# A change to a kernel

A Trainium2 kernel in raw Bass. Each change is traced through the code before it is run; then its result is given, and at the end why.

## The inputs

From the reference program:

~~~python
kernel_name = 'mk_dlrm_tower_d1_rec_r8_8725f2'
~~~

The reference program's inputs, by name, type and shape:

~~~text
dense_ctx: float32 [1024, 16]
ids: int32 [1024, 32]
tbl_0: float32 [1250, 16]
tbl_1: float32 [1000, 16]
tbl_2: float32 [1000, 16]
tbl_3: float32 [1000, 16]
tbl_4: float32 [125000, 16]
tbl_5: float32 [1250, 16]
tbl_6: float32 [12500, 16]
tbl_7: float32 [1000, 16]
tbl_8: float32 [1000, 16]
tbl_9: float32 [12500, 16]
tbl_10: float32 [1000, 16]
tbl_11: float32 [12500, 16]
tbl_12: float32 [12500, 16]
tbl_13: float32 [12500, 16]
tbl_14: float32 [1000, 16]
tbl_15: float32 [1250, 16]
tbl_16: float32 [1000, 16]
tbl_17: float32 [125000, 16]
tbl_18: float32 [1250, 16]
tbl_19: float32 [1000, 16]
tbl_20: float32 [12500, 16]
tbl_21: float32 [12500, 16]
tbl_22: float32 [12500, 16]
tbl_23: float32 [1250, 16]
tbl_24: float32 [125000, 16]
tbl_25: float32 [1000, 16]
tbl_26: float32 [125000, 16]
tbl_27: float32 [1000, 16]
tbl_28: float32 [12500, 16]
tbl_29: float32 [125000, 16]
tbl_30: float32 [1250, 16]
tbl_31: float32 [1000, 16]
W_top1: float32 [208, 512]
b_top1: float32 [512]
W_top2: float32 [512, 256]
b_top2: float32 [256]
W_top3: float32 [256, 1]
L0_rec_W0: float32 [32, 32, 64]
L0_rec_W1: float32 [32, 64, 64]
L0_rec_W2: float32 [32, 64, 64]
~~~

## The kernel

This version passes the check below.

~~~python
from contextlib import ExitStack
import numpy as np
import concourse.bass as bass
from concourse import mybir
F32 = mybir.dt.float32
I32 = mybir.dt.int32
U32 = mybir.dt.uint32
ALU = mybir.AluOpType
ACT = mybir.ActivationFunctionType
AX_X = mybir.AxisListType.X
P = 128
FIELDS = 32
DIM = 16
BATCH = 1024
MAPS = 64
SAMPLES = 64
COLS = SAMPLES * DIM
HALF = 512
SH = SAMPLES // 2
STREAMS = BATCH // SAMPLES
TB = 2 * SAMPLES
TILES = BATCH // TB
GROUPS = P // FIELDS
GATHERS = SAMPLES // GROUPS
ROWS = 2 * FIELDS
NCH = FIELDS * MAPS // P
BASES = [1, 5, 9, 13, 0, 2, 3, 4, 6, 7, 8, 10, 11, 12, 14, 15]
L0CH = 4
H1, H2 = 512, 256
DENSE = 16
ZD_ROWS = MAPS + DENSE
Y_ROW = 96
ZD_BUFS = 3
ZG_BUFS = 4
DMA_RING = 8192
CHUNKS = {(0, 0): [(4, 0)], (0, 1): [(4, 0), (10, 2)], (0, 2): [(12, 4)],
          (1, 0): [(4, 0)], (1, 1): [(14, 2)], (1, 2): [(4, 1), (8, 3)]}
CHUNKS_AT = {(0, 1): [(14, 2)], (0, 2): [(6, 1), (8, 1)], (1, 1): [(12, 4)], (STREAMS - 1, 2): [(12, 4)]}
ORDER = [(0, 0, 0), (0, 1, 0), (1, 0, 0), (0, 2, 0), (1, 1, 0), (0, 2, 1)]
for _t in range(1, TILES):
    ORDER += [(2 * _t - 1, 2, 0), (2 * _t, 0, 0), (2 * _t - 1, 2, 1), (2 * _t, 1, 0), (2 * _t + 1, 0, 0),
              (2 * _t, 1, 1), (2 * _t + 1, 1, 0), (2 * _t, 2, 0)]
ORDER += [(STREAMS - 1, 2, 0)]
SUMS_AFTER = [5, 5, 4]
GATHERS_FIRST = 24
GATHERS_EARLY = 8
GATHERS_AFTER = {(0, 1, 1): [3, 3], (1, 1, 0): [3, 3], (0, 2, 0): [3, 3, 2, 2], (1, 2, 0): [3], (1, 2, 1): [2, 2, 3]}
GATHERS_AFTER_AT = {(0, 1, 0): [3, 5], (0, 2, 0): [3], (1, 1, 0): [3, 3, 3, 3], (0, 2, 1): [3],
                    (STREAMS - 1, 2, 0): [0, 0, 0, 0]}
def chunks(stream, layer):
    return CHUNKS_AT.get((stream, layer), CHUNKS[stream % 2, layer])
class Plan:
    def __init__(self):
        self.dve, self.pool, self.merged = [], [], []
        nd = ng = 0
        for stream, layer, part in ORDER:
            parts = chunks(stream, layer)
            first = sum(map(sum, parts[:part]))
            split = first + parts[part][0]
            n = split + parts[part][1]
            dve = [("dve", nd + i, j, min(2, split - j)) for i, j in enumerate(range(first, split, 2))]
            pool = [("pool", ng + i, j, 1) for i, j in enumerate(range(split, n))]
            merged, taken = [], 0
            for i, item in enumerate(dve):
                merged.append(item)
                while taken < len(pool) and (taken + 1) * len(dve) <= (i + 1) * (len(pool) + 1):
                    merged.append(pool[taken])
                    taken += 1
            self.dve.append(dve)
            self.pool.append(pool)
            self.merged.append(merged + pool[taken:])
            nd += len(dve)
            ng += len(pool)
PLAN = Plan()
def last_part(q):
    stream, layer, part = ORDER[q]
    return part == len(chunks(stream, layer)) - 1
def end_of(stream, layer):
    return ORDER.index((stream, layer, len(chunks(stream, layer)) - 1))
def phases_to(stream, layer):
    return sum(last_part(q) for q in range(end_of(stream, layer) + 1))
def phase_before(stream, layer):
    if layer > 0:
        return stream, layer - 1
    return (stream - 2, 2) if stream > 1 else None
def sums_at():
    items = [(q, x) for q in range(len(ORDER)) for x in range(len(PLAN.dve[q]))]
    at = {}
    for q, (_, layer, _) in enumerate(ORDER):
        if last_part(q):
            i = items.index((q, len(PLAN.dve[q]) - 1)) + SUMS_AFTER[layer]
            at[q] = items[i] if i < len(items) else None
    return at
def evacuations(stream, layer):
    return sum(last_part(q) and ORDER[q][1] < 2 for q in range(end_of(stream, layer) + 1))
def build_cin_tower(nc, ids, dense_t, tables, w0a, w0b, w12, wtop1, btop1, wtop2, btop2, wtop3, eye, out):
    with ExitStack() as ctx:
        def sb(name, shape, dt=F32):
            return ctx.enter_context(nc.sbuf_tensor(name, shape, dt))
        def psum(name, shape):
            return ctx.enter_context(nc.psum_tensor(name, shape, F32))
        def sem(name):
            return ctx.enter_context(nc.semaphore(name))
        rolled = sb("rolled", [P, 2, NCH, COLS])
        zd = sb("zd", [P, ZD_BUFS, 2, COLS])
        zg = sb("zg", [P, ZG_BUFS, COLS])
        xk_sb = sb("xk_sb", [P, 2, COLS])
        base = sb("base", [P, COLS])
        relu_ab = sb("relu_ab", [P, 2, HALF])
        emb = sb("emb", [P, 2, GATHERS * DIM])
        ids_sb = sb("ids_sb", [P, 1 + STREAMS * GATHERS], I32)
        index = sb("index", [P, STREAMS * GATHERS], I32)
        w0 = sb("w0", [P, L0CH + 1, MAPS])
        w12_sb = sb("w12_sb", [P, 2, NCH, MAPS])
        wt1a = sb("wt1a", [P, H1])
        wt1b = sb("wt1b", [ZD_ROWS, H1])
        wt2 = sb("wt2", [P, H1 // P, H2])
        wt3 = sb("wt3", [P, H2 // P])
        bt1 = sb("bt1", [P, H1 // P])
        bt2 = sb("bt2", [P, H2 // P])
        eye_sb = sb("eye_sb", [P, P])
        zpart = sb("zpart", [P, 2, 3, 2, SH])
        z01 = sb("z01", [P, TB])
        z2d_y = sb("z2d_y", [P, BATCH])
        h1 = sb("h1", [P, H1 // P, TB])
        h2 = sb("h2", [P, H2 // P, TB])
        z2d, y_sb = z2d_y[0:ZD_ROWS, :], z2d_y[Y_ROW:Y_ROW + 1, :]
        w0rev = zg[:, 0, 0:L0CH * MAPS].rearrange("p (j k) -> p j k", k=MAPS)
        acc = psum("acc", [P, 2, HALF])
        xk_ps = psum("xk_ps", [P, 2, COLS])
        stage = psum("stage", [P, HALF])
        mlp = psum("mlp", [P, HALF])
        scratch = nc.dram_tensor("x0_scratch", [STREAMS, ROWS, COLS], F32, kind="Internal").ap()
        first_ids_in = sem("first_ids_in")
        later_ids_in = sem("later_ids_in")
        first_index = sem("first_index")
        later_index = sem("later_index")
        w0_in = sem("w0_in")
        w0_ready = sem("w0_ready")
        const_in = sem("const_in")
        const_count = 16 * 10
        gathered = [sem("gathered_a"), sem("gathered_b")]
        scratch_in = [sem("scratch_a_in"), sem("scratch_b_in")]
        base_in = sem("base_in")
        rolled_in = [[sem(f"rolled_{'ab'[s]}{j}_in") for j in range(NCH)] for s in range(2)]
        base_ps = sem("base_ps")
        squares_ready = sem("squares_ready")
        zd_ready = sem("zd_ready")
        zd_used = sem("zd_used")
        zg_ready = sem("zg_ready")
        zg_used = sem("zg_used")
        xk_ps_ready = sem("xk_ps_ready")
        xk_sb_ready = sem("xk_sb_ready")
        relu_ready = sem("relu_ready")
        reduced = sem("reduced")
        zsum_done = sem("zsum_done")
        zsum_sb = sem("zsum_sb")
        h1_done = sem("h1_done")
        h1_sb = sem("h1_sb")
        h2_done = sem("h2_done")
        h2_sb = sem("h2_sb")
        y_done = sem("y_done")
        y_ready = sem("y_ready")
        last_z01_done = sem("last_z01_done")
        last_z01_sb = sem("last_z01_sb")
        last_z2_done = sem("last_z2_done")
        last_z2_sb = sem("last_z2_sb")
        last_h1_done = sem("last_h1_done")
        last_h1_sb = sem("last_h1_sb")
        last_h2_done = sem("last_h2_done")
        last_h2_sb = sem("last_h2_sb")
        out_done = sem("out_done")
        block = ctx.enter_context(nc.Block())
        def repeated(x, w):
            return bass.AP(x.tensor, x.offset, [x.ap[0], [0, w], x.ap[-1]])
        def by_half(x):
            return x.rearrange("p (s h b) -> p s h b", s=2, h=2)
        last_h1_bank = [xk_ps[:, 0, 0:TB], xk_ps[:, 0, HALF:HALF + TB], stage[:, 0:TB], acc[:, 0, 0:TB]]
        last_h2_bank = [mlp[:, 0:TB], acc[:, 1, 0:TB]]
        last_y_bank = xk_ps[0:1, 0, 0:TB]
        @block.sync
        def _(sp):
            def store_scratch(i):
                sp.wait_ge(gathered[i % 2], 16 * GATHERS * (i // 2 + 1))
                for copy in range(2):
                    sp.dma_start(scratch[i, copy * FIELDS:(copy + 1) * FIELDS, :].rearrange(
                        "f (g c) -> (f g) c", g=GROUPS), emb[:, i % 2, :]).then_inc(scratch_in[i % 2], 16)
            def rows_from(first, i, step):
                return bass.AP(scratch.tensor, scratch.offset + (i * ROWS + first) * COLS,
                               [[COLS, FIELDS], [step * COLS, GROUPS], [1, COLS]])
            def load_stream(i):
                s = i % 2
                sp.wait_ge(scratch_in[s], 32 * (i // 2 + 1))
                if i > 0:
                    sp.wait_ge(base_ps, 2 * i)
                    sp.wait_ge(squares_ready, i)
                sp.dma_start(base[:, :], rows_from(0, i, 0)).then_inc(base_in, 16)
                user = (i - 2, 2) if i > 1 else (i, 1)
                for who, n, first, w in [x for q in range(len(ORDER)) if ORDER[q][:2] == user
                                         for x in PLAN.merged[q]]:
                    if i > 1:
                        sp.wait_ge(zd_ready if who == "dve" else zg_ready, n + 1)
                    for j in range(first, first + w):
                        sp.dma_start(rolled[:, s, j, :], rows_from(BASES[j], i, 1)).then_inc(rolled_in[s][j], 16)
            sp.dma_start(ids_sb[:, 0:1 + GATHERS], ids[:, 0:1 + GATHERS]).then_inc(first_ids_in, 16)
            sp.dma_start(ids_sb[:, 1 + GATHERS:], ids[:, 1 + GATHERS:]).then_inc(later_ids_in, 16)
            sp.dma_start(w0[:, :, :], w0a).then_inc(w0_in, 16)
            sp.dma_start(w0rev, w0b).then_inc(w0_in, 16)
            sp.dma_start(w12_sb[:, 0, :, :], w12[0]).then_inc(const_in, 16)
            sp.dma_start(w12_sb[:, 1, :, :], w12[1]).then_inc(const_in, 16)
            sp.dma_start(eye_sb[:, :], eye).then_inc(const_in, 16)
            sp.dma_start(wt1a[:, :], wtop1[0:P, :]).then_inc(const_in, 16)
            sp.dma_start(wt1b[:, :], wtop1[P:P + ZD_ROWS, :]).then_inc(const_in, 16)
            sp.dma_start(wt2[:, :, :], wtop2.rearrange("(c p) n -> p c n", p=P)).then_inc(const_in, 16)
            sp.dma_start(wt3[:, :], wtop3).then_inc(const_in, 16)
            sp.dma_start(bt1[:, :], btop1).then_inc(const_in, 16)
            sp.dma_start(bt2[:, :], btop2).then_inc(const_in, 16)
            sp.dma_start(z2d[MAPS:ZD_ROWS, :], dense_t).then_inc(const_in, 16)
            for i in range(STREAMS):
                store_scratch(i)
                load_stream(i)
            sp.wait_ge(y_ready, TILES)
            sp.dma_start(out.rearrange("b o -> o b"), y_sb[:, :]).then_inc(out_done, 16)
            sp.wait_ge(out_done, 16)
        @block.gpsimd
        def _(pool):
            def gather(g):
                i, c = g // GATHERS, g % GATHERS
                if c == 0:
                    if i == 1:
                        pool.wait_ge(later_index, 1)
                    if i > 1:
                        pool.wait_ge(scratch_in[i % 2], 32 * (i // 2))
                pool.indirect_dma_start(emb[:, i % 2, c * DIM:(c + 1) * DIM], None, tables,
                                        bass.IndirectOffsetOnAxis(index[:, g:g + 1].bitcast(U32), 0)
                                        ).then_inc(gathered[i % 2], 16)
            def product(q, n, j):
                stream, layer, _ = ORDER[q]
                s = stream % 2
                if n >= ZG_BUFS:
                    pool.wait_ge(zg_used, n - ZG_BUFS + 1)
                if layer == 1:
                    pool.wait_ge(rolled_in[s][j], 16 * (stream // 2 + 1))
                nc.gpsimd.tensor_tensor(zg[:, n % ZG_BUFS, :], rolled[:, s, j, :], xk_sb[:, s, :],
                                        ALU.mult).then_inc(zg_ready, 1)
            total = STREAMS * GATHERS
            pool.wait_ge(first_index, 1)
            done = 0
            def gathers(n):
                nonlocal done
                for g in range(done, min(total, done + n)):
                    gather(g)
                    done = g + 1
            gathers(GATHERS_FIRST)
            pool.wait_ge(zd_ready, len(PLAN.dve[0]))
            gathers(GATHERS_EARLY)
            for q, (stream, layer, part) in enumerate(ORDER):
                if PLAN.pool[q]:
                    pool.wait_ge(xk_sb_ready, 4 * evacuations(*phase_before(stream, layer)))
                for x, (_, n, j, _) in enumerate(PLAN.pool[q]):
                    product(q, n, j)
                    gathers(GATHERS_AFTER_AT.get(ORDER[q], GATHERS_AFTER.get((stream % 2, layer, part)))[x])
        @block.vector
        def _(dve):
            dve.wait_ge(first_ids_in, 16)
            nc.vector.tensor_tensor(index[:, 0:GATHERS], ids_sb[:, 1:1 + GATHERS],
                                    ids_sb[:, 0:1].to_broadcast([P, GATHERS]), ALU.add).then_inc(first_index, 1)
            dve.wait_ge(later_ids_in, 16)
            nc.vector.tensor_tensor(index[:, GATHERS:], ids_sb[:, 1 + GATHERS:],
                                    ids_sb[:, 0:1].to_broadcast([P, (STREAMS - 1) * GATHERS]),
                                    ALU.add).then_inc(later_index, 1)
            dve.wait_ge(w0_in, 32)
            nc.vector.tensor_tensor(w0[:, 0:L0CH, :], w0[:, 0:L0CH, :], w0rev,
                                    ALU.add).then_inc(w0_ready, 1)
            def reduce_d(q):
                stream, layer, _ = ORDER[q]
                s, t = stream % 2, stream // 2
                if layer == 0 and s == 0 and t > 1:
                    dve.wait_ge(zsum_done, t - 1)
                dve.wait_ge(relu_ready, phases_to(stream, layer))
                nc.vector.tensor_reduce(zpart[:, t % 2, layer, s, :],
                                        relu_ab[:, s, :].rearrange("p (b d) -> p b d", d=DIM),
                                        AX_X, ALU.add).then_inc(reduced, 1)
            sums = sums_at()
            for q, (stream, layer, _) in enumerate(ORDER):
                s = stream % 2
                if layer == 0:
                    dve.wait_ge(base_ps, 2 * (stream + 1))
                else:
                    dve.wait_ge(xk_ps_ready, 4 * evacuations(*phase_before(stream, layer)))
                for x, (_, n, j, w) in enumerate(PLAN.dve[q]):
                    if n >= ZD_BUFS:
                        dve.wait_ge(zd_used, n - ZD_BUFS + 1)
                    for c in range(j, j + w):
                        if layer == 0 or (layer == 1 and c >= L0CH):
                            dve.wait_ge(rolled_in[s][c], 16 * (stream // 2 + 1))
                    nc.vector.tensor_tensor(zd[:, n % ZD_BUFS, 0:w, :], rolled[:, s, j:j + w, :],
                                            repeated(xk_ps[:, s, :], w), ALU.mult).then_inc(zd_ready, 1)
                    for r in sums:
                        if sums[r] == (q, x):
                            reduce_d(r)
            for r in sums:
                if sums[r] is None:
                    reduce_d(r)
        @block.scalar
        def _(act):
            def base_to_ps(i):
                s = i % 2
                if i > 1:
                    act.wait_ge(zd_ready, PLAN.dve[end_of(i - 2, 2)][-1][1] + 1)
                act.wait_ge(base_in, 16 * (i + 1))
                for h in range(2):
                    nc.scalar.copy(xk_ps[:, s, h * HALF:(h + 1) * HALF],
                                   base[:, h * HALF:(h + 1) * HALF]).then_inc(base_ps, 1)
            def squares(i):
                nc.scalar.activation(xk_sb[:, i % 2, :], base[:, :], ACT.Square).then_inc(squares_ready, 1)
            def evacuate(stream, layer):
                s = stream % 2
                who, n, _, _ = PLAN.merged[end_of(stream, layer)][-1]
                act.wait_ge(zd_used if who == "dve" else zg_used, n + 1)
                if layer < 2:
                    for dst, ready in ((xk_ps, xk_ps_ready), (xk_sb, xk_sb_ready)):
                        for h in range(2):
                            for copy in range(2):
                                nc.scalar.activation(
                                    dst[copy * MAPS:(copy + 1) * MAPS, s, h * HALF:(h + 1) * HALF],
                                    acc[h * MAPS:(h + 1) * MAPS, s, :], ACT.Relu).then_inc(ready, 1)
                before = phase_before(stream, layer)
                if before is not None:
                    act.wait_ge(reduced, phases_to(*before))
                nc.scalar.activation(relu_ab[:, s, :], acc[:, s, :], ACT.Relu).then_inc(relu_ready, 1)
            def zsum_to_sb(m):
                act.wait_ge(zsum_done, m + 1)
                nc.scalar.copy(z01[:, :], mlp[:, 0:TB]).then_inc(zsum_sb, 1)
                nc.scalar.copy(z2d[0:MAPS, m * TB:(m + 1) * TB], mlp[0:MAPS, TB:2 * TB]).then_inc(zsum_sb, 1)
            def h1_to_sb(m):
                act.wait_ge(h1_done, m + 1)
                for c in range(H1 // P):
                    nc.scalar.activation(h1[:, c, :], mlp[:, c * TB:(c + 1) * TB], ACT.Relu,
                                         bias=bt1[:, c:c + 1]).then_inc(h1_sb, 1)
            def h2_to_sb(m):
                act.wait_ge(h2_done, m + 1)
                for c in range(H2 // P):
                    nc.scalar.activation(h2[:, c, :], mlp[:, c * TB:(c + 1) * TB], ACT.Relu,
                                         bias=bt2[:, c:c + 1]).then_inc(h2_sb, 1)
            def y_to_sb(m):
                act.wait_ge(y_done, m + 1)
                nc.scalar.copy(y_sb[:, m * TB:(m + 1) * TB], mlp[0:1, 0:TB]).then_inc(y_ready, 1)
            base_to_ps(0)
            squares(0)
            evacuate(0, 0)
            base_to_ps(1)
            evacuate(0, 1)
            squares(1)
            evacuate(1, 0)
            evacuate(1, 1)
            act.wait_ge(const_in, const_count)
            for t in range(1, TILES):
                a, b, m = 2 * t, 2 * t + 1, t - 1
                base_to_ps(a)
                evacuate(a - 2, 2)
                squares(a)
                evacuate(a, 0)
                base_to_ps(b)
                evacuate(b - 2, 2)
                squares(b)
                evacuate(b, 0)
                zsum_to_sb(m)
                evacuate(a, 1)
                h1_to_sb(m)
                evacuate(b, 1)
                h2_to_sb(m)
                y_to_sb(m)
            evacuate(STREAMS - 2, 2)
            evacuate(STREAMS - 1, 2)
            act.wait_ge(last_z01_done, 1)
            nc.scalar.copy(z01[:, :], stage[:, 0:TB]).then_inc(last_z01_sb, 1)
            m = TILES - 1
            act.wait_ge(last_z2_done, 1)
            nc.scalar.copy(z2d[0:MAPS, m * TB:], mlp[0:MAPS, TB:2 * TB]).then_inc(last_z2_sb, 1)
            for c in range(H1 // P):
                act.wait_ge(last_h1_done, c + 1)
                nc.scalar.activation(h1[:, c, :], last_h1_bank[c], ACT.Relu, bias=bt1[:, c:c + 1]
                                     ).then_inc(last_h1_sb, 1)
            for c in range(H2 // P):
                act.wait_ge(last_h2_done, c + 1)
                nc.scalar.activation(h2[:, c, :], last_h2_bank[c], ACT.Relu, bias=bt2[:, c:c + 1]
                                     ).then_inc(last_h2_sb, 1)
            act.wait_ge(y_done, TILES)
            nc.scalar.copy(y_sb[:, m * TB:], last_y_bank).then_inc(y_ready, 1)
        @block.tensor
        def _(pe):
            def phase(q, **between):
                stream, layer, part = ORDER[q]
                s = stream % 2
                merged = PLAN.merged[q]
                before = phase_before(stream, layer)
                if before is not None and part == 0:
                    pe.wait_ge(relu_ready, phases_to(*before))
                for i, (who, n, j, w) in enumerate(merged):
                    pe.wait_ge(zd_ready if who == "dve" else zg_ready, n + 1)
                    for c in range(w):
                        weights = w0[:, j + c, :] if layer == 0 else w12_sb[:, layer - 1, j + c, :]
                        z = zd[:, n % ZD_BUFS, c, :] if who == "dve" else zg[:, n % ZG_BUFS, :]
                        for h in range(2):
                            end = nc.tensor.matmul(acc[h * MAPS:(h + 1) * MAPS, s, :], weights,
                                                   z[:, h * HALF:(h + 1) * HALF],
                                                   start=(j + c == 0),
                                                   stop=(i == len(merged) - 1 and c == w - 1
                                                         and last_part(q)))
                    end.then_inc(zd_used if who == "dve" else zg_used, 1)
                    if layer == 0 and i == 0:
                        pe.wait_ge(squares_ready, stream + 1)
                        for h in range(2):
                            nc.tensor.matmul(acc[h * MAPS:(h + 1) * MAPS, s, :], w0[:, L0CH, :],
                                             xk_sb[:, s, h * HALF:(h + 1) * HALF], start=False, stop=False)
                    if "early" in between and i == 0:
                        between["early"]()
                    if "late" in between and i == len(merged) * 2 // 3:
                        between["late"]()
            def half_sums(m, dst, layer):
                for h in range(2):
                    end = nc.tensor.matmul(by_half(dst)[:, :, h, :], eye_sb[:, h * MAPS:(h + 1) * MAPS],
                                           zpart[:, m % 2, layer, :, :], start=True, stop=True)
                return end
            def zsum(m):
                pe.wait_ge(reduced, phases_to(2 * m + 1, 2))
                if m > 0:
                    pe.wait_ge(y_ready, m)
                half_sums(m, mlp[0:MAPS, 0:TB], 0)
                half_sums(m, mlp[MAPS:P, 0:TB], 1)
                half_sums(m, mlp[0:MAPS, TB:2 * TB], 2).then_inc(zsum_done, 1)
            def mlp1(m):
                pe.wait_ge(zsum_sb, 2 * (m + 1))
                for c in range(H1 // P):
                    dst = mlp[:, c * TB:(c + 1) * TB]
                    nc.tensor.matmul(dst, wt1a[:, c * P:(c + 1) * P], z01[:, :], start=True, stop=False)
                    end = nc.tensor.matmul(dst, wt1b[:, c * P:(c + 1) * P], z2d[:, m * TB:(m + 1) * TB],
                                           start=False, stop=True)
                end.then_inc(h1_done, 1)
            def mlp2(m):
                pe.wait_ge(h1_sb, 4 * (m + 1))
                for c in range(H2 // P):
                    for k in range(H1 // P):
                        end = nc.tensor.matmul(mlp[:, c * TB:(c + 1) * TB], wt2[:, k, c * P:(c + 1) * P],
                                               h1[:, k, :], start=(k == 0), stop=(k == H1 // P - 1))
                end.then_inc(h2_done, 1)
            def mlp3(m):
                pe.wait_ge(h2_sb, 2 * (m + 1))
                for k in range(H2 // P):
                    end = nc.tensor.matmul(mlp[0:1, 0:TB], wt3[:, k:k + 1], h2[:, k, :],
                                           start=(k == 0), stop=(k == H2 // P - 1))
                end.then_inc(y_done, 1)
            pe.wait_ge(w0_ready, 1)
            pe.wait_ge(const_in, const_count)
            def last_sums():
                pe.wait_ge(reduced, phases_to(STREAMS - 1, 1))
                half_sums(TILES - 1, stage[0:MAPS, 0:TB], 0)
                half_sums(TILES - 1, stage[MAPS:P, 0:TB], 1).then_inc(last_z01_done, 1)
            for q in range(6):
                phase(q)
            for m in range(TILES - 1):
                q = 6 + 8 * m
                for x in range(5):
                    phase(q + x)
                phase(q + 5, late=lambda: zsum(m))
                phase(q + 6, late=lambda: mlp1(m))
                phase(q + 7, early=lambda: mlp2(m), late=lambda: mlp3(m))
            phase(len(ORDER) - 1, late=last_sums)
            m = TILES - 1
            pe.wait_ge(last_z01_sb, 1)
            pe.wait_ge(relu_ready, phases_to(STREAMS - 2, 2))
            for c in range(H1 // P):
                nc.tensor.matmul(last_h1_bank[c], wt1a[:, c * P:(c + 1) * P], z01[:, :], start=True, stop=False)
            pe.wait_ge(y_ready, m)
            pe.wait_ge(reduced, phases_to(STREAMS - 1, 2))
            half_sums(m, mlp[0:MAPS, TB:2 * TB], 2).then_inc(last_z2_done, 1)
            pe.wait_ge(last_z2_sb, 1)
            for c in range(H1 // P):
                nc.tensor.matmul(last_h1_bank[c], wt1b[:, c * P:(c + 1) * P], z2d[:, m * TB:],
                                 start=False, stop=True).then_inc(last_h1_done, 1)
            for k in range(H1 // P):
                pe.wait_ge(last_h1_sb, k + 1)
                for c in range(H2 // P):
                    end = nc.tensor.matmul(last_h2_bank[c], wt2[:, k, c * P:(c + 1) * P], h1[:, k, :],
                                           start=(k == 0), stop=(k == H1 // P - 1))
                    if k == H1 // P - 1:
                        end.then_inc(last_h2_done, 1)
            for k in range(H2 // P):
                pe.wait_ge(last_h2_sb, k + 1)
                end = nc.tensor.matmul(last_y_bank, wt3[:, k:k + 1], h2[:, k, :],
                                       start=(k == 0), stop=(k == H2 // P - 1))
            end.then_inc(y_done, 1)
def layout(inputs):
    p = np.arange(P)
    base = np.array(BASES)
    m = (base[:, None] + p[None, :] % 4 + p[None, :] // 4) % FIELDS
    h = np.broadcast_to(p % MAPS, m.shape)
    w12 = np.stack([np.asarray(inputs[f"L0_rec_W{n}"])[m, h].transpose(1, 0, 2) for n in (1, 2)])
    W0 = np.asarray(inputs["L0_rec_W0"])
    h0 = np.broadcast_to(p // 4, m.shape)
    w0a = np.zeros((P, L0CH + 1, MAPS), np.float32)
    w0a[:, 0:L0CH] = W0[m, h0].transpose(1, 0, 2)[:, 0:L0CH]
    w0a[0:P:4, L0CH] = W0[np.arange(FIELDS), np.arange(FIELDS)]
    w0b = np.array(W0[h0, m].transpose(1, 0, 2)[:, 0:L0CH])
    w0b[3:P:4, L0CH - 1] = 0.0
    tables = [np.asarray(inputs[f"tbl_{f}"]) for f in range(FIELDS)]
    first = np.concatenate([[0], np.cumsum([len(x) for x in tables])[:-1]]).astype(np.int32)
    ids = np.asarray(inputs["ids"]).reshape(STREAMS, GROUPS, GATHERS, FIELDS).transpose(3, 1, 0, 2)
    ids = np.concatenate([np.repeat(first, GROUPS)[:, None], ids.reshape(P, STREAMS * GATHERS)], axis=1)
    return {
        "ids": ids.astype(np.int32),
        "dense_t": np.asarray(inputs["dense_ctx"]).T,
        "tables": np.concatenate(tables),
        "w0a": w0a, "w0b": w0b, "w12": w12,
        "wtop1": np.asarray(inputs["W_top1"]), "btop1": np.asarray(inputs["b_top1"]).reshape(-1, P).T,
        "wtop2": np.asarray(inputs["W_top2"]), "btop2": np.asarray(inputs["b_top2"]).reshape(-1, P).T,
        "wtop3": np.asarray(inputs["W_top3"]).reshape(-1, P).T,
        "eye": np.eye(P, dtype=np.float32),
    }
def kernel(**inputs):
    from concourse import bacc
    from concourse.bass_utils import run_bass_kernel_spmd
    arrays = {f"{k}_in": np.ascontiguousarray(v) for k, v in layout(inputs).items()}
    nc = bacc.Bacc("TRN2", target_bir_lowering=False, num_devices=1,
                   dynamic_dma_scratch_size=DMA_RING)
    aps = {k[:-3]: nc.dram_tensor(k, v.shape, mybir.dt.from_np(v.dtype), kind="ExternalInput").ap()
           for k, v in arrays.items()}
    out = nc.dram_tensor("y_out", (BATCH, 1), F32, kind="ExternalOutput").ap()
    build_cin_tower(nc, out=out, **aps)
    r = run_bass_kernel_spmd(nc, [arrays], core_ids=[0])
    return r.results[0]["y_out"]
~~~

## The check

Each version is built for the chip and then run in the instruction-level simulator with its race detector on. The run must end, and the outputs must be finite and agree with the reference within bounds. A version can fail by a data race, a semaphore race, a deadlock, NaN or inf, wrong values, a read of memory that it has not written, or a refusal by the build. The simulator fills memory that was never written with NaN and refuses most reads of bytes that still belong to an earlier tile.

## Change 1, to the kernel above

~~~diff
--- before.py
+++ after.py
@@ -35,7 +35,7 @@
 DMA_RING = 8192
 CHUNKS = {(0, 0): [(4, 0)], (0, 1): [(4, 0), (10, 2)], (0, 2): [(12, 4)],
           (1, 0): [(4, 0)], (1, 1): [(14, 2)], (1, 2): [(4, 1), (8, 3)]}
-CHUNKS_AT = {(0, 1): [(14, 2)], (0, 2): [(6, 1), (8, 1)], (1, 1): [(12, 4)], (STREAMS - 1, 2): [(12, 4)]}
+CHUNKS_AT = {(0, 1): [(14, 2)], (0, 2): [(6, 1), (8, 1)], (STREAMS - 1, 2): [(12, 4)]}
 ORDER = [(0, 0, 0), (0, 1, 0), (1, 0, 0), (0, 2, 0), (1, 1, 0), (0, 2, 1)]
 for _t in range(1, TILES):
     ORDER += [(2 * _t - 1, 2, 0), (2 * _t, 0, 0), (2 * _t - 1, 2, 1), (2 * _t, 1, 0), (2 * _t + 1, 0, 0),
@@ -45,8 +45,9 @@
 GATHERS_FIRST = 24
 GATHERS_EARLY = 8
 GATHERS_AFTER = {(0, 1, 1): [3, 3], (1, 1, 0): [3, 3], (0, 2, 0): [3, 3, 2, 2], (1, 2, 0): [3], (1, 2, 1): [2, 2, 3]}
-GATHERS_AFTER_AT = {(0, 1, 0): [3, 5], (0, 2, 0): [3], (1, 1, 0): [3, 3, 3, 3], (0, 2, 1): [3],
+GATHERS_AFTER_AT = {(0, 1, 0): [4, 6], (0, 2, 0): [3], (1, 1, 0): [3, 4], (0, 2, 1): [4],
                     (STREAMS - 1, 2, 0): [0, 0, 0, 0]}
+GATHERS_MORE = {(2 * t, 1, 1): 3 for t in range(1, 6)}
 def chunks(stream, layer):
     return CHUNKS_AT.get((stream, layer), CHUNKS[stream % 2, layer])
 class Plan:
@@ -260,6 +261,7 @@
                 for x, (_, n, j, _) in enumerate(PLAN.pool[q]):
                     product(q, n, j)
                     gathers(GATHERS_AFTER_AT.get(ORDER[q], GATHERS_AFTER.get((stream % 2, layer, part)))[x])
+                gathers(GATHERS_MORE.get(ORDER[q], 0))
         @block.vector
         def _(dve):
             dve.wait_ge(first_ids_in, 16)
@@ -350,8 +352,8 @@
             squares(0)
             evacuate(0, 0)
             base_to_ps(1)
+            squares(1)
             evacuate(0, 1)
-            squares(1)
             evacuate(1, 0)
             evacuate(1, 1)
             act.wait_ge(const_in, const_count)
@@ -366,11 +368,11 @@
                 squares(b)
                 evacuate(b, 0)
                 zsum_to_sb(m)
+                h1_to_sb(m)
                 evacuate(a, 1)
-                h1_to_sb(m)
-                evacuate(b, 1)
                 h2_to_sb(m)
                 y_to_sb(m)
+                evacuate(b, 1)
             evacuate(STREAMS - 2, 2)
             evacuate(STREAMS - 1, 2)
             act.wait_ge(last_z01_done, 1)
@@ -390,7 +392,7 @@
             nc.scalar.copy(y_sb[:, m * TB:], last_y_bank).then_inc(y_ready, 1)
         @block.tensor
         def _(pe):
-            def phase(q, **between):
+            def phase(q, between={}):
                 stream, layer, part = ORDER[q]
                 s = stream % 2
                 merged = PLAN.merged[q]
@@ -414,10 +416,8 @@
                         for h in range(2):
                             nc.tensor.matmul(acc[h * MAPS:(h + 1) * MAPS, s, :], w0[:, L0CH, :],
                                              xk_sb[:, s, h * HALF:(h + 1) * HALF], start=False, stop=False)
-                    if "early" in between and i == 0:
-                        between["early"]()
-                    if "late" in between and i == len(merged) * 2 // 3:
-                        between["late"]()
+                    if i in between:
+                        between[i]()
             def half_sums(m, dst, layer):
                 for h in range(2):
                     end = nc.tensor.matmul(by_half(dst)[:, :, h, :], eye_sb[:, h * MAPS:(h + 1) * MAPS],
@@ -463,10 +463,10 @@
                 q = 6 + 8 * m
                 for x in range(5):
                     phase(q + x)
-                phase(q + 5, late=lambda: zsum(m))
-                phase(q + 6, late=lambda: mlp1(m))
-                phase(q + 7, early=lambda: mlp2(m), late=lambda: mlp3(m))
-            phase(len(ORDER) - 1, late=last_sums)
+                phase(q + 5, {0: lambda: zsum(m), 4: lambda: mlp1(m)})
+                phase(q + 6, {2: lambda: mlp2(m), 6: lambda: mlp3(m)})
+                phase(q + 7)
+            phase(len(ORDER) - 1, {10: last_sums})
             m = TILES - 1
             pe.wait_ge(last_z01_sb, 1)
             pe.wait_ge(relu_ready, phases_to(STREAMS - 2, 2))
~~~

### Trace

1. The diff, in order.
- `CHUNKS_AT` loses `(1, 1)`, so stream 1 layer 1 becomes `(14, 2)`: 7 DVE items and 2 Pool items.
- `GATHERS_AFTER_AT` gets new counts, and `GATHERS_MORE` adds 3 gathers after `(2t,1,1)` for t = 1 to 5. Touched: `emb`, `gathered`, `scratch_in`.
- ScalarE: `squares(1)` moves above `evacuate(0, 1)`. Touched: `xk_sb[:,1]`, `base`, `squares_ready`.
- ScalarE loop: `h1_to_sb(m)` goes above `evacuate(a, 1)`, and `evacuate(b, 1)` goes below `y_to_sb(m)`. Touched: `mlp`, `h1`, `h2`, `relu_ready`.
- TensorE: `phase` takes a dict keyed by item index. zsum and mlp1 sit in phase q+5, mlp2 and mlp3 in q+6, `last_sums` at key 10 of the final phase.

2. List lengths and the gather total. Pool items of (0,1,0) are 2 with `[4, 6]`; (0,2,0) has 1 with `[3]`; (1,1,0) has 2 with `[3, 4]`; (0,2,1) has 1 with `[4]`. Every list matches its item count. The total starts at 24+8 = 32, then 42, 45, 52, 56. Each t adds 3+7+6+6+10 = 32, plus 3 for t ≤ 5. After t = 5 it is 56+175 = 231, and in t = 6 it reaches the needed 256. All 256 gathers are issued.

3. Can Pool now block by gathering too early? Gather g = 16i waits `scratch_in[i % 2] >= 32 * (i // 2)`, so SP must have stored stream i-2, hence passed `load_stream(i-3)`, which waits for all products of (i-5, 2) and for `squares_ready` i-3.
- i = 5, g = 80: falls in (3,1,0). Products of (0,2) are past.
- i = 9, g = 144: the count before (6,1,1) is 136, after its two items 142, and the extra 3 cover 144. Needs (4,2), issued in t = 2, and squares(5), also t = 2.
- i = 15, g = 240: falls in (11,2,1), 234 to 241. Needs (10,2), issued in t = 5, and squares(11).
None depends on a later Pool instruction. `emb` reuse is held by the full scratch count for that slot.

4. Can Pool gather too late? Stream 2t layer 0 needs 32t+16 gathers before Pool stops at (2t,1,1). At t = 1 that is 48 against 66; at t = 7 all 256 are done. Stream 2t+1 needs 32t+32: at t = 1, 64 against 75. No hang here.

5. `squares(1)` early. It writes `xk_sb[:,1]`, first used by stream 1, and reads `base` after `base_to_ps(1)` waited `base_in >= 32`. SP reloads `base` for stream 2 only after `base_ps >= 4` and `squares_ready >= 2`. This closes.

6. Relative order of evacuations on ScalarE. `relu_ready` is compared with `phases_to`, which counts by `ORDER`. Layer ends in a trip of `ORDER` are (a,0), (b-2,2), (b,0), (a,1), (b,1); the new ScalarE body evacuates in that same order. The counts still name the same phases.

7. Does the moved MLP work cycle? Phase q+5 has `(10, 2)`: 5+2 = 7 items, so keys 0 and 4 exist. zsum at i=0 waits `reduced` for (b-2,2). Its reduction comes 4 DVE items after the end of q+2, at the last item of q+4, before q+5. ScalarE runs `zsum_to_sb` after `evacuate(b, 0)`, whose matmuls are in q+4. mlp1 at i=4 needs `zsum_sb`, and ScalarE then waits `h1_done`, incremented before q+5 ends. `evacuate(a, 1)` follows.
Phase q+6 has 7+2 = 9 items, so keys 2 and 6 exist. mlp2 waits `h1_sb`, already produced; mlp3 waits `h2_sb`, after `evacuate(a, 1)`, which needs only q+5's end. DVE item 4 of q+6 is followed by the reduction of (a,1), also satisfied. No cycle.

8. Bank `mlp`: could TensorE write while ScalarE reads? zsum waits `y_ready`, mlp1 waits `zsum_sb`, mlp2 waits `h1_sb`, mlp3 waits `h2_sb`. Each write follows the completed copies, as the PSUM page of the Trainium skill requires per bank and quadrant.

9. Final phase: `phase(len(ORDER) - 1, {10: last_sums})`. Does item 10 exist? `ORDER[-1]` is (15, 2, 0). `CHUNKS_AT[(STREAMS - 1, 2)]` is still `[(12, 4)]`. In `Plan`, first = 0, split = 12, n = 16. DVE items come from `range(0, 12, 2)`: 0, 2, 4, 6, 8, 10, six items of width 2. Pool items come from `range(12, 16)`: four. `merged` holds 10 items in all.
`for i, (who, n, j, w) in enumerate(merged)` gives i = 0 to 9, and the call is guarded by `if i in between`. Key 10 is never reached. The old position was 10*2//3 = 6, which was reached.

10. Consequence. `last_sums` is called nowhere else, and it holds the only `.then_inc(last_z01_done, 1)`. ScalarE, after `evacuate(STREAMS - 1, 2)`, runs `act.wait_ge(last_z01_done, 1)` with the value 0. TensorE runs `pe.wait_ge(last_z01_sb, 1)`, whose only increment sits behind that ScalarE wait. SP then waits `y_ready >= 8`, which stays at 7. Nothing else increments these semaphores, so all three engines wait for ever.

11. Weighing. The gather counts, the ScalarE order and the shared `mlp` bank close, and no earlier race was found. The missing call at key 10 stops every schedule at the tail, before the last-tile banks are touched. The forecast is a deadlock with ScalarE on `last_z01_done` and TensorE on `last_z01_sb`.

Verdict before the run: it deadlocks (chance of passing: 3 in 100).

### Result

The version deadlocked.

~~~text
DeadlockException: Deadlock detected!
simulate(): machine quiescent with 14 timeline(s) still parked — deadlock:
  Core 0: ACT is stuck at I-3064 (TensorCopy, kernel.py:379): last_z01_done (Sem162) is 0 and must be >= 1. Nothing found on this core adds to it.
  Core 0: SP is stuck at I-572 (DMACopy, kernel.py:224): y_ready (Sem161) is 7 and must be >= 8. ACT I-3080 (TensorCopy, kernel.py:392) would add 1, but comes 8 instructions after I-3064, where
~~~

## Trying a fix

Steps 9 and 10 found this fault: key 10 misses the ten items numbered 0 to 9, so ACT I-3064 sees last_z01_done at 0 and SP I-572 sees y_ready at 7, not 8; the SP line is cut. Key 9 runs last_sums and keeps it late.

~~~diff
--- before.py
+++ after.py
@@ -467,5 +467,5 @@
                 phase(q + 6, {2: lambda: mlp2(m), 6: lambda: mlp3(m)})
                 phase(q + 7)
-            phase(len(ORDER) - 1, {10: last_sums})
+            phase(len(ORDER) - 1, {9: last_sums})
             m = TILES - 1
             pe.wait_ge(last_z01_sb, 1)
~~~

Key 9 is the last item, so last_z01_done reaches 1. The reduction of (15, 1) follows the fifth DVE item of (14, 2), so TensorE can pass its wait. stage is a bank of its own and untouched until then. The other keys, 0 and 4 of seven items and 2 and 6 of nine, exist. The remaining risk is a fault in the tail that the deadlock hid, but its waits are unchanged, so a pass is expected. Chance of passing: 93 in 100.

The patched version passed the check.

The run confirms that `last_sums` at key 9 lets the tail finish, with no second fault behind it; the patched version was not run on a chip. The patch cures the fault by emitting the lost sums and gives up nothing of the change. It places them after the last item's matmuls of the final phase. The fixed key still depends on `merged` holding at least ten items, so a chunk list that gives fewer would lose the call again.

## Why change 1 failed

The deciding rule is that a wait needs an increment somewhere in the emitted program; it comes from the code. Before the change, `len(merged) * 2 // 3` always gave a position inside a non-empty list, so the call could not be lost. The Trainium skill's page on debugging hangs names unsatisfiable semaphore waits as a cause of hangs, so a chip would hang too (not run).

The trace in hindsight. The forecast of a deadlock was right, and by the real cause; steps 9 and 10 decided it.

Step 6 has one slip: "Layer ends in a trip of `ORDER` are (a,0), (b-2,2), (b,0), (a,1), (b,1)". A trip ends six layers, the last being (a,2) from `(2 * _t, 2, 0)`. ScalarE takes that one as `evacuate(a - 2, 2)` in the next trip or after the loop, so the order conclusion survives. Step 7 has another: `evacuate(a, 1)` does not need only q+5's end, since it also waits `reduced` for (a,0). DVE does that reduction after the first item of q+3, so the conclusion of no cycle stands.

The gather totals 56, 231 and 256 and the item counts 7 and 9 recount correctly. The pass of the patched version shows that the checker accepts the moved ScalarE work and the gather counts with key 9; it settles nothing about the chip.

To carry over. When a relative position such as `len(merged) * 2 // 3` becomes a fixed item key tested with `if i in between`, count the items of each phase that receives a key, and find the increments that vanish if a key is out of range.
